# A change to a kernel

A Trainium2 kernel in raw Bass. Each change is traced through the code before it is run; then its result is given, and at the end why.

## The inputs

From the reference program:

~~~python
kernel_name = 'mk_xattn_ffn_d2_seqx_r4_0e161b'
~~~

The reference program's inputs, by name, type and shape:

~~~text
x: float32 [16, 128, 256]
ctx_1024: float32 [16, 128, 256]
mask_Bx1x1xS2_ik0: int32 [16, 1, 1, 128]
L0_xattn_Wq: float32 [256, 256]
L0_xattn_bq: float32 [256]
L0_xattn_Wk: float32 [256, 256]
L0_xattn_bk: float32 [256]
L0_xattn_Wv: float32 [256, 256]
L0_xattn_bv: float32 [256]
L0_xattn_gamma: float32 [256]
L0_xattn_beta: float32 [256]
L0_ffn_Wr: float32 [8, 256]
L0_ffn_br: float32 [8]
L0_ffn_Wl1: float32 [8, 256, 1024]
L0_ffn_bl1: float32 [8, 1024]
L0_ffn_Wl2: float32 [8, 512, 256]
L0_ffn_bl2: float32 [8, 256]
L0_ffn_biases_N: float32 [8]
L1_xattn_Wq: float32 [256, 1024]
L1_xattn_Wk: float32 [256, 1024]
L1_xattn_Wv: float32 [256, 1024]
L1_xattn_Wk_ip: float32 [256, 1024]
L1_xattn_Wv_ip: float32 [256, 1024]
L1_xattn_Wk_ap: float32 [256, 1024]
L1_xattn_Wv_ap: float32 [256, 1024]
L1_xattn_Wo: float32 [1024, 256]
L1_xattn_bo: float32 [256]
L1_xattn_rel_k: float32 [33, 64]
L1_xattn_rel_v: float32 [33, 64]
L1_xattn_alpha: float32 []
L1_xattn_beta: float32 []
L1_ffn_w1: float32 [1024, 256]
L1_ffn_conv_w: float32 [1024, 1, 3]
L1_ffn_conv_b: float32 [1024]
L1_ffn_w2: float32 [256, 1024]
~~~

## The kernel

This version passes the check below. Parts that the changes do not touch are left out, as marked.

~~~python
from contextlib import ExitStack
import itertools
import numpy as np
import concourse.bass as bass
from concourse import mybir
F32 = mybir.dt.float32
BF16 = mybir.dt.bfloat16
I32 = mybir.dt.int32
U32 = mybir.dt.uint32
ALU = mybir.AluOpType
ACT = mybir.ActivationFunctionType
X = mybir.AxisListType.X
P = 128
# ... lines 14 to 34 left out
N_TILES = (NB * P * TOPK + NE * (P - 1)) // P
class Link:
    def __init__(self, eng, sem, per):
        self.eng, self.sem, self.per, self.n, self.base = eng, sem, per, 0, 0
    def begin(self, b):
        self.base, self.n = b * self.per, 0
    def add(self, ins):
        ins.then_inc(self.sem, 1)
        self.n += 1
        assert self.n <= self.per, self.n
        return self.base + self.n
    def wait(self, count):
        apart(self.eng, self.sem, count)
    def __call__(self, ins):
        self.wait(self.add(ins))
    def end(self):
        assert self.n == self.per, (self.n, self.per)
def since(eng, sem, count):
    if isinstance(count, int) and count <= 0:
        return
    eng.wait_ge(sem, count)
def apart(eng, sem, count):
    if not isinstance(count, int):
        count = eng.to_reg(count)
        eng.wait_ge(sem, 1)
    since(eng, sem, count)
def constants():
    c = {}
# ... lines 63 to 69 stand in the diff
    for n, part in enumerate(MASKED_PARTS):
        parts[n::STRIP] = part
    c["masked"] = parts
    e = np.arange(NE, dtype=np.float32)
    c["expert"] = np.tile(e, (P, 1))
    c["list"] = np.tile(e * ROWS_E, (P, 1))
    c["sizes"] = np.tile(np.arange(NB, dtype=np.float32) * P, (P, 1))
    c["upto"] = np.tile((e[None, :] <= e[:, None]).astype(np.float32).reshape(1, -1), (P, 1))
    c["tiles"] = np.tile(np.arange(N_TILES, dtype=np.float32), (P, 1))
    i, j = np.arange(P)[:, None], np.arange(TEXT)[None, :]
    c["behind_band"] = (j - i >= MAXREL).astype(np.float32)
    return c
CONST = constants()
CONST_AT = {}
_at = 0
for _name, _a in CONST.items():
    CONST_AT[_name] = (_at, _at + _a.shape[1])
    _at += _a.shape[1]
CONST_W = _at
def layer0(nc, t, shared):
    with ExitStack() as ctx:
        early, used = shared["early"], [0]
        def sb(name, shape, dt=F32):
            n = int(np.prod(shape[1:]))
            if dt != F32 or used[0] + n > early.shape[1]:
                return ctx.enter_context(nc.sbuf_tensor(name, shape, dt))
            a = early[:, used[0]:used[0] + n]
            used[0] += n
            if len(shape) == 3:
                a = a.rearrange("p (a b) -> p a b", a=shape[1])
            if len(shape) == 4:
                a = a.rearrange("p (a b c) -> p a b c", a=shape[1], b=shape[2])
            return a
# ... lines 103 to 108 left out
        def cst(name):
            a, z = CONST_AT[name]
            return const[:, a:z]
        ident, before, ones = cst("ident"), cst("before"), cst("ones")
# ... lines 113 to 178 left out
        S = [ps(f"a_S{j}", [P, MT0, P]) for j in range(HPT)]
        M = [ps(f"a_M{j}", [P, 512]) for j in range(2)]
        T = [ps(f"a_T{j}", [P, 512]) for j in range(2)]
# ... lines 182 to 225 left out
        def there(b):
            return not isinstance(b, int) or 0 <= b < NB
# ... lines 228 to 242 left out
        def text_store(eng, n, copied, count):
            k, dst, rows, _ = text_part(n)
# ... lines 245 to 247 left out
        def _(sp):
# ... lines 249 to 297 left out
        def _(pool):
# ... lines 299 to 305 left out
            def inverse_std(link, eps, ready, done, b, k):
                apart(pool, ready, b + 1)
# ... lines 308 to 318 left out
            def scatter(b, p):
                apart(pool, g["slot"], b + 1)
# ... lines 321 to 323 left out
            def masks(b, p):
                if not isinstance(b, int) or b > 1:
                    apart(pool, g["s_mm"], b - 1)
                for u in range(2):
                    nc.gpsimd.tensor_scalar(keep[p][:, u, :], mask_in[p][:, :], 0.0, cst("side")[:, u:u + 1], ALU.is_equal, ALU.is_lt)
                nc.gpsimd.tensor_scalar(masked[p][:, :], mask_in[p][:, :], 0.0, cst("masked"), ALU.is_equal, ALU.mult)\
# ... lines 330 to 335 left out
            def steps(b, i, p):
# ... lines 337 to 346 left out
                if there(b - 3):
                    if there(b - 1):
                        apart(pool, g["p_sb"], 4 * (b - 1) + HPT)
# ... lines 350 to 354 left out
        def _(act):
# ... lines 356 to 390 left out
            def attended(b):
                act.wait_ge(g["pv_mm"], b + 1)
                since(act, g["ot_mm"], b)
                nc.scalar.activation(oT[:, :, :], T[0][:, :].rearrange("p (m n) -> p m n", m=MT0), ACT.Copy).then_inc(g["ot_sb"], 1)
            def next_rows(b):
                act.wait_ge(g["t1_mm"], b + 1)
                since(act, g["r_mm"], b)
                nc.scalar.activation(xn1T[:, :, :], T[1][:, 0:D].rearrange("p (c n) -> p c n", c=KD), ACT.Copy).then_inc(g["t1_sb"], 1)
# ... lines 399 to 402 left out
            def text_values(halves):
                for n in halves:
                    k, _, rows, bank = text_part(n)
# ... lines 406 to 443 left out
        def _(pe):
# ... lines 445 to 451 left out
            def strips(out, w, src, tiles, done):
                for m in tiles:
# ... lines 454 to 496 left out
            def attend(b, p):
# ... lines 498 to 500 left out
                for m in range(MT0):
                    for k in range(HPT):
                        strip, side = 2 * (m % 2) + k // 2, 2 * (m // 2) + k % 2
                        ins = nc.tensor.matmul(T[0][k * STRIP:(k + 1) * STRIP, m * P:(m + 1) * P], va[p][:, m * HPT + k, :],
                                               pT[strip][:, side, :], start=True, stop=True, tile_position=(0, k * STRIP))
                ins.then_inc(g["pv_mm"], 1)
            def attention(b):
                pe.wait_ge(g["ot_sb"], b + 1)
                for m in range(MT0):
                    ins = nc.tensor.transpose(T[0][:, m * P:(m + 1) * P], oT[:, m, :], ident)
                ins.then_inc(g["ot_mm"], 1)
            def next_rows(b, p):
                pe.wait_ge(g["xn1"], b + 1)
                since(pe, g["prefix"], b)
                for c in range(KD):
                    ins = nc.tensor.transpose(T[1][:, c * P:(c + 1) * P], xn1[p][:, c * P:(c + 1) * P], ident)
                ins.then_inc(g["t1_mm"], 1)
            def router(b):
# ... lines 519 to 521 left out
                for c in range(KD):
                    ins = nc.tensor.matmul(T[1][:, D:D + NE], xn1T[:, c, :], wr[:, c, :], start=(c == 0), stop=(c == KD - 1))
                ins.then_inc(g["r_mm"], 1)
            def places(b):
                pe.wait_ge(g["chosen"], b + 1)
                nc.tensor.matmul(T[1][:, D + NE:D + 2 * NE], before, chosen[:, :], start=True, stop=True)
                nc.tensor.matmul(T[1][:, D + 2 * NE:D + 3 * NE], ones, chosen[:, :], start=True, stop=True)\
                    .then_inc(g["pos_mm"], 1)
            def text_values(halves):
                for n in halves:
# ... lines 532 to 578 left out
        def _(dve):
# ... lines 580 to 594 left out
            def norm_rows(b, p):
                dve.wait_ge(g["rstd"], b + 1)
                since(dve, g["t_mm"], b - 1)
                nc.vector.tensor_scalar(xn[p][:, :], x_in[p][:, :], agg[:, 0, 0:1], rstd[:, 0, 1:2], ALU.subtract, ALU.mult)\
# ... lines 599 to 602 left out
            def keys(b, p):
# ... lines 604 to 606 left out
                for c in range(KD):
                    ins = nc.vector.scalar_tensor_tensor(kT[:, c, :, :], M[1][:, c * P:(c + 1) * P].unsqueeze(1).to_broadcast([P, 2, P]),
                                                         bk[:, c:c + 1], keep[p][:, :, :], ALU.add, ALU.mult)
# ... lines 610 to 617 left out
            o = T[0][:, :].rearrange("p (h d) -> p h d", h=NH)
# ... lines 619 to 622 left out
            def attention_out(done):
                out.wait(done)
                nc.vector.tensor_tensor(att[:, :, :], o[:, :, 0:DH0], den[:, :].unsqueeze(2).to_broadcast([P, NH, DH0]), ALU.mult)\
# ... lines 626 to 635 left out
            def out_var(done):
                apart(dve, l_out, done)
                nc.vector.bn_aggr(agg[:, 1, :], stat[:, 1, :]).then_inc(g["var1"], 1)
            def rows_scaled(b):
                dve.wait_ge(g["rstd1"], b + 1)
                return out.add(nc.vector.scalar_tensor_tensor(attf, attf, agg[:, 1, 0:1], gamma[:, :], ALU.subtract, ALU.mult))
            def rows_out(b, i, p, done):
                since(dve, s_x1out[p], 16 * i)
                out.wait(done)
                nc.vector.scalar_tensor_tensor(x1[p][:, :], attf, rstd[:, 1, 1:2], x_res[p][:, :], ALU.mult, ALU.add)\
# ... lines 646 to 651 left out
            def rows_normal(b, i, p):
                dve.wait_ge(g["rstd2"], b + 1)
                since(dve, s_sc[p], 32 * i)
                nc.vector.tensor_scalar(xn1[p][:, :], x1[p][:, :], agg[:, 2, 0:1], rstd[:, 2, 1:2], ALU.subtract, ALU.mult)\
                    .then_inc(g["xn1"], 1)
            def choose_score(b):
# ... lines 658 to 660 left out
                return pick.add(nc.vector.tensor_tensor(score[:, :], T[1][:, D:D + NE], br[:, :], ALU.add))
# ... lines 662 to 671 left out
            def choose_hot(b, done):
                pick.wait(done)
                return pick.add(nc.vector.tensor_tensor(hot(b), cst("expert").unsqueeze(1).to_broadcast([P, TOPK, NE]),
# ... lines 675 to 680 left out
            def list_counts(b):
                place.begin(b)
                dve.wait_ge(g["pos_mm"], b + 1)
                done = place.add(nc.vector.tensor_tensor(at_row[:, :], T[1][:, D + NE:D + 2 * NE], base[:, :], ALU.add))
                nc.vector.tensor_tensor(base[:, :], T[1][:, D + 2 * NE:D + 3 * NE], base[:, :], ALU.add).then_inc(g["prefix"], 1)
                return done
            def list_rows(b, done):
                place.wait(done)
                return place.add(nc.vector.tensor_tensor(picked_row[:, :, :], hot(b),
                                                         at_row[:, :].unsqueeze(1).to_broadcast([P, TOPK, NE]), ALU.mult))
# ... lines 691 to 703 left out
            fin(nc.vector.tensor_copy(base[:, :], cst("list")))
# ... lines 705 to 754 left out
            fin(nc.vector.tensor_tensor(count[:, :], base[:, :], cst("list"), ALU.subtract))
            nc.vector.tensor_copy(count_i[:, :], count[:, :]).then_inc(s_count, 1)
            fin(nc.vector.tensor_tensor(cmp16[:, :, :], count[:, :].unsqueeze(2).to_broadcast([P, NE, NB]),
                                        cst("sizes").unsqueeze(1).to_broadcast([P, NE, NB]), ALU.is_gt))
            fin(nc.vector.tensor_reduce(ntile[:, :], cmp16[:, :, :], X, ALU.add))
            fin(nc.vector.tensor_tensor(cmp8[:, :, :], cst("upto").rearrange("p (a b) -> p a b", a=NE),
                                        ntile[:, :].unsqueeze(1).to_broadcast([P, NE, NE]), ALU.mult))
            fin(nc.vector.tensor_reduce(tile_end[:, :], cmp8[:, :, :], X, ALU.add))
            fin(nc.vector.tensor_tensor(tile_start[:, :], tile_end[:, :], ntile[:, :], ALU.subtract))
            fin(nc.vector.scalar_tensor_tensor(shift[:, :], tile_start[:, :], -float(P), cst("list"), ALU.mult, ALU.add))
            fin(nc.vector.tensor_scalar(last[:, :], tile_end[:, NE - 1:NE], -1.0, None, ALU.add))
            fin(nc.vector.tensor_scalar(tt[:, :], cst("tiles"), last[:, 0:1], None, ALU.min))
# ... lines 767 to 770 left out
            fin(nc.vector.tensor_tensor(cmpt[:, :, :], cst("expert").unsqueeze(1).to_broadcast([P, N_TILES, NE]),
                                        te[:, :].unsqueeze(2).to_broadcast([P, N_TILES, NE]), ALU.is_equal))
            fin(nc.vector.tensor_tensor(cmpt[:, :, :], cmpt[:, :, :], shift[:, :].unsqueeze(1).to_broadcast([P, N_TILES, NE]), ALU.mult))
            fin(nc.vector.tensor_reduce(tr[:, :], cmpt[:, :, :], X, ALU.add))
            fin(nc.vector.scalar_tensor_tensor(tr[:, :], tt[:, :], float(P), tr[:, :], ALU.mult, ALU.add))
            nc.vector.tensor_copy(shared["tile_row"][:, :], tr[:, :])
            fin.end()
            for n in range(EARLY_HALVES - 4, EARLY_HALVES - 2):
                k, _, rows, bank = text_part(n)
# ... lines 780 to 782 left out
def experts(nc, t, shared):
    with ExitStack() as ctx:
        def sb(name, shape, dt=F32):
            return ctx.enter_context(nc.sbuf_tensor(name, shape, dt))
# ... lines 787 to 817 left out
        names = "rt_mm rt_sb g_mm u_mm bias_sb w_gate w_up silu hid y_mm y_sb"
# ... lines 819 to 831 left out
        def there(n):
            return not isinstance(n, int) or 0 <= n < N_TILES
        block = ctx.enter_context(nc.Block())
        @block.sync
        def _(sp):
# ... lines 837 to 864 left out
        def _(pool):
# ... lines 866 to 869 left out
        def _(act):
# ... lines 871 to 874 left out
            def activate(n, p):
                since(act, g["hid"], n - 1)
                act.wait_ge(g["bias_sb"], n + 1)
                apart(act, g["g_mm"], n + 1)
                for m in range(KH):
                    ins = nc.scalar.activation(gate[p][:, m, :], G[p][:, m, :], ACT.Silu, bias=bias[p][:, m:m + 1])
                ins.then_inc(g["silu"], 1)
# ... lines 882 to 900 left out
        def _(pe):
# ... lines 902 to 917 left out
            def gates(n, p):
                first_products(n, p, G, 0, g["w_gate"], g["silu"], g["g_mm"])
# ... lines 920 to 941 left out
        def _(dve):
            dve.wait_ge(shared["s_experts"], shared["experts_ready"])
            def combine():
# ... lines 945 to 948 left out
                lk.add(nc.vector.tensor_tensor(chances.rearrange("p (b k) e -> p b k e", b=NB), onehot[:, :, :, :],
                                               shared["escore"][:, :, :].unsqueeze(2).to_broadcast([P, NB, TOPK, NE]), ALU.mult))
                lk(nc.vector.tensor_tensor(shifts, flat, shared["shift"][:, :].unsqueeze(1).to_broadcast([P, NB * TOPK, NE]), ALU.mult))
# ... lines 952 to 957 left out
                lk(nc.vector.tensor_tensor(weights[:, :, :], val, tot.unsqueeze(2).to_broadcast([P, NB, TOPK]), ALU.mult))
                lk.end()
            def bias_columns(n, p, e):
                since(dve, g["silu"], n - 1)
# ... lines 962 to 970 left out
            def hidden(n, p):
                since(dve, g["y_mm"], n - 1)
                dve.wait_ge(g["silu"], n + 1)
                apart(dve, g["u_mm"], n + 1)
                for m in range(KH):
                    ins = nc.vector.scalar_tensor_tensor(hidT[p][:, m, :], U[p][:, m, :], bias[p][:, KH + m:KH + m + 1], gate[p][:, m, :],
                                                         ALU.add, ALU.mult)
# ... lines 978 to 986 left out
            for out_copy in shared["s_text_out"][2:]:
                dve.wait_ge(out_copy, 16 * EARLY_HALVES // TEXT_BANKS)
            combine()
            dve.wait_ge(s_b2, 16)
            def steps(n, i, p):
                nonlocal e_out, e_ahead
                if p == 0:
                    e_out, e_ahead = expert_of(dve, n), expert_of(dve, n + 1) if there(n + 1) else None
                e_next = expert_of(dve, n + 2) if there(n + 2) else None
                if there(n + 2):
                    gate_weights(n + 2, p, e_next)
                if there(n + 1):
                    hidden(n + 1, 1 - p)
                if there(n + 2):
                    up_weights(n + 2, p, e_next)
                    bias_columns(n + 2, p, e_next)
                since(dve, s_out[p], 16 * i)
                apart(dve, g["y_mm"], n + 1)
                nc.vector.tensor_tensor(out[p][:, :], Y[:, :], b2[:, bass.ds(e_out, 1), :].rearrange("p o n -> p (o n)"), ALU.add)\
                    .then_inc(g["y_sb"], 1)
                e_out, e_ahead = e_ahead, e_next
            by_tile(steps)(dve)
HID = 1024
MH = HID // P
# ... lines 1011 to 1016 stand in the diff
INNER = NH * DH1
MT1 = INNER // P
NREL = 2 * MAXREL + 1
NSTEP = NREL - 1
BH = P // NSTEP
BT = NH // BH
STREAMS = [(0, TEXT), (TEXT, TEXT + IMG), (TEXT + IMG, P)]
NS = len(STREAMS)
SCALE1 = 1.0 / DH1 ** 0.5
RELW = P - 1 + TEXT
REL_LO = P - 1 - MAXREL
LAYER1_PARTS = 16
L1_EARLY = ["Wq", "Wk0", "Wk1", "Wk2", "Wv0", "Wv1"]
HS = NH // 2
MS = MT1 // 2
NPAIR = NB // 2
SHORT = [(s, z - a) for s, (a, z) in enumerate(STREAMS) if s]
NSHORT = P - TEXT
NGROUP = 2
BG = NB // NGROUP
ROWS_OF = [z - a for a, z in STREAMS]
VALUE_TILES = [(s, at, min(at + P, NB * ROWS_OF[s])) for s in range(NS) for at in range(0, NB * ROWS_OF[s], P)]
TEXT_TILES = sum(s == 0 for s, _, _ in VALUE_TILES)
FIRST_TILES = TEXT_TILES + 2
# ... lines 1041 to 1054 left out
        self.n, self.bank = 0, 0
# ... lines 1056 to 1065 left out
        self.n, self.bank = n + 1, 1 - k
        return n, k
class Front:
# ... lines 1069 to 1090 left out
    def inverse_std(self, pool, b):
        nc, rstd, agg, lk = self.nc, self.rstd, self.agg, Link(pool, self.l_pool, 2)
        since(pool, self.g["xn"], b)
        apart(pool, self.g["var"], b + 1)
# ... lines 1095 to 1097 left out
        nc.gpsimd.tensor_scalar(rstd[:, 2:3], agg[:, 0:1], rstd[:, 1:2], -1.0, ALU.mult, ALU.mult).then_inc(self.g["rstd"], 1)
    def whole_rows(self, pool, b, p):
        apart(pool, self.g["rnd"], b + 1)
# ... lines 1101 to 1120 left out
    def units(self, dve, b, p):
# ... lines 1122 to 1126 left out
        lk(nc.vector.tensor_scalar(self.unit1[p][:, :], self.peak1[:, :], FLOOR, 1.0 / LEVELS, ALU.max, ALU.mult))
        since(dve, self.g["rnd"], b)
        nc.vector.reciprocal(self.inv1[:, :], self.unit1[p][:, :]).then_inc(self.g["inv1"], 1)
def attention1(nc, t, shared):
    with ExitStack() as ctx:
        def sb(name, shape, dt=F32):
            return ctx.enter_context(nc.sbuf_tensor(name, shape, dt))
# ... lines 1134 to 1139 left out
        def cst(name):
            a, z = CONST_AT[name]
            return const[:, a:z]
        ident = cst("ident")
# ... lines 1144 to 1150 left out
        relT = {n: sb(f"c_rel{n}T", [P, NREL]) for n in "kv"}
# ... lines 1152 to 1157 left out
        taps = sb("c_taps", [P, MH, 3])
# ... lines 1159 to 1162 left out
        two = range(2)
        wf, wunit = [weights[f"Wk{s}"].rearrange("p k n -> p (k n)") for s, _ in SHORT], shared["ffn_unit"]
# ... lines 1165 to 1188 left out
        value_c = {0: text_c, **{s: [short_c[s][:, c, :] for c in range(KD)] for s, _ in SHORT}}
# ... lines 1190 to 1199 left out
        S = ps("c_S", [P, NH, P])
        T = [ps(f"c_T{k}", [P, 512]) for k in two]
# ... lines 1202 to 1236 left out
        W = [(relT["k"][:, :], t["L1_relk"]), (relT["v"][:, :], t["L1_relv"]),
             (steps_v[:, :], t["L1_relv_rows"]), (first_row[:, :], t["L1_relv_first"].partition_broadcast(P)), (bo[:, :], t["L1_bo"].partition_broadcast(P)),
             (alphas[:, :], t["L1_alphas"].partition_broadcast(P)),
             (taps[:, :, :], t["L1_conv_w"].rearrange("(m p) k -> p m k", p=P))]
        W_READY = 16 * len(W)
        def sheared(d, at, step, parts, width):
            part, head, _ = d.ap
# ... lines 1244 to 1254 left out
        def there(b):
            return not isinstance(b, int) or b < NB
# ... lines 1257 to 1262 left out
        def _(sp):
# ... lines 1264 to 1272 left out
            def rel_in(b, i, p):
                for h in two:
                    apart(sp, s_relout[h], 16 * (b + 1))
                since(sp, g["s_sub"], 2 * (b - 1))
                sp.dma_start(bias[p][:, :, :], sheared(rel_d[p], P - 1, -1, P, TEXT)).then_inc(s_relin[p], 16)
            def prob_out(b, i, p):
                apart(sp, g["soft"], 2 * b + 2)
# ... lines 1280 to 1300 left out
            sp.dma_start(wf[0].rearrange("p (k n) -> p k n", k=KD), t["L1_w1T"].rearrange("(k p) n -> p k n", p=P)).then_inc(s_ffn, 16)
            sp.dma_start(wf[1].rearrange("p (k n) -> p k n", k=MH), t["L1_w2T"].rearrange("(k p) n -> p k n", p=P)).then_inc(s_ffn, 16)
# ... lines 1303 to 1314 left out
            apart(sp, g["filled"], TURNS_AHEAD)
            for q in two:
                load_context(2 + q, q)
            def steps(b, i, p, first, last):
                if there(b + 3):
                    apart(sp, g["x2"], b + 2)
                    load(b + 3, 1 - p)
                if p == 1 and there(b + 1):
                    apart(sp, g["s_mm"], 2 * b + 2)
                    for q in two:
                        load_keys(b + 1 + q, q)
                if not first and there(b + 1):
                    apart(sp, g["pv_mm"], 4 * b)
                    load_values(b + 1, 1 - p)
                if p == 1 and there(b + 3):
                    apart(sp, g["filled"], Turns.at(i, 1) + TO_KEYS)
# ... lines 1331 to 1348 left out
        def _(pool):
            lk = Link(pool, l_pool, 1)
            def pick_rows(b, i, p):
                apart(pool, s_pick[p], 32 * i)
                nc.gpsimd.tensor_copy(pick[p][:, :], shared["tile_rows"][:, bass.ds(b, 1), :].rearrange("p o k -> p (o k)"))\
                    .then_inc(g["pick"], 1)
            def gather(b, p):
                apart(pool, g["x2"], b - 1)
                apart(pool, g["pick"], b + 1)
# ... lines 1358 to 1360 left out
            def inverse_std(b, p):
                apart(pool, g["var"], b + 1)
# ... lines 1363 to 1367 left out
                since(pool, g["x3"], b - 1)
                nc.gpsimd.tensor_tensor(x2b[p][:, :], x2[p][:, :], bo[:, :], ALU.add).then_inc(g["x2b"], 1)
            def normalise(b, p, h):
                hs = slice(h * HS, (h + 1) * HS)
                pool.wait_ge(g["share"], 2 * b + h + 1)
                for s, (a, z) in enumerate(STREAMS):
                    ins = nc.gpsimd.tensor_tensor(soft[p][:, hs, a:z], soft[p][:, hs, a:z],
                                                  share[:, s, hs].unsqueeze(2).to_broadcast([P, HS, z - a]), ALU.mult)
                ins.then_inc(g["soft"], 1)
            def tails(b, p):
                pool.wait_ge(g["soft"], 2 * b + 2)
                since(pool, g["bandv"], b)
                nc.gpsimd.tensor_tensor(far[:, :, :], soft[p][:, :, 0:TEXT],
                                        cst("behind_band").unsqueeze(1).to_broadcast([P, NH, TEXT]), ALU.mult).then_inc(g["tails"], 1)
            nc.gpsimd.memset(feed.round_up[:, :], ROUND).then_inc(feed.s_round, 1)
            for p in two:
                pick_rows(p, 0, p)
                gather(p, p)
            for h in two:
                nc.gpsimd.memset(relw[h][:, :, 0:REL_LO + 1], 0.0).then_inc(s_clear, 1)
            nc.gpsimd.memset(relk[:, :], 0.0).then_inc(s_clear, 1)
            inverse_std(0, 0)
            pick_rows(2, 1, 0)
            gather(2, 0)
            inverse_std(1, 1)
# ... lines 1393 to 1399 stand in the diff
                if there(b + 2):
                    inverse_std(b + 2, p)
                if there(b + 3):
                    pick_rows(b + 3, i + 1 + p, 1 - p)
                    gather(b + 3, 1 - p)
                for h in range(2):
                    normalise(b, p, h)
                tails(b, p)
            by_batch(steps)(pool)
            for q in two:
                feed.inverse_std(pool, q)
            feed.whole_rows(pool, 0, 0)
        @block.scalar
        def _(act):
            turns = Turns()
            def empty(dst, view, **kw):
                n, k = turns.next()
                act.wait_ge(g["filled"], n + 1)
                nc.scalar.activation(dst, view(T[k]), ACT.Copy, **kw).then_inc(g["emptied"], 1)
            def parts(m):
                return lambda bank: bank[:, :].rearrange("p (m n) -> p m n", m=m)
            def projected(dst, tiles):
                for a, z in tiles:
                    n = 2 * (z - a)
                    empty(dst[:, a:z, :, 0:TEXT].rearrange("p m q n -> p (m q) n"),
                          lambda bank: bank[:, 0:n * TEXT].rearrange("p (m n) -> p m n", m=n))
            def queries(p, halves):
                for u in halves:
                    empty(qT[p][:, u * MS:(u + 1) * MS, :], parts(MS), scale=SCALE1)
            def short_keys():
                def step(u, first):
                    for k in two:
# ... lines 1432 to 1437 left out
                        for h in range(NGROUP):
                            apart(act, g["emptied"], m * NGROUP + h + 1)
# ... lines 1440 to 1445 left out
            def values(tiles):
                for k in tiles:
# ... lines 1448 to 1455 left out
            def windows(b, i, p, halves, at):
                lo, hi = REL_LO + 1, REL_LO + NREL
                for h in halves:
# ... lines 1459 to 1461 left out
                    r, w = T[k][:, 0:HS * NSTEP].rearrange("p (h r) -> p h r", h=HS), relw[h]
# ... lines 1463 to 1542 left out
        def _(pe):
            pe.wait_ge(shared["s_layer1"], 16 * LAYER1_PARTS)
            turns = Turns()
            def turn():
                n, k = turns.next()
                since(pe, g["emptied"], n - 1)
                return n, T[k]
            def taken(n):
                pe.wait_ge(g["emptied"], n + 1)
            def transposes(parts):
                n, bank = turn()
# ... lines 1554 to 1557 left out
            def short_keys():
                for m in range(MT1):
                    for h in range(NGROUP):
                        _, bank = turn()
# ... lines 1562 to 1569 left out
            def values(tiles):
                for s, a, z in tiles:
                    for w in two:
                        n, bank = turn()
# ... lines 1574 to 1580 left out
            def projected(weight):
                for first_tile, end in PAIR_TILES:
                    n, bank = turn()
# ... lines 1584 to 1589 left out
            def queries(n_rows):
                taken(n_rows)
                for u in two:
                    n, bank = turn()
# ... lines 1594 to 1601 left out
            def distances(p):
                for u in two:
                    n, bank = turn()
# ... lines 1605 to 1667 left out
            nc.tensor.matmul(O[0][:, 0, 0:2], cst("ones"), wsum[:, :], start=True, stop=True).then_inc(s_total, 1)
# ... lines 1669 to 1717 left out
        def _(dve):
# ... lines 1719 to 1721 left out
            def rows(b, i, p):
# ... lines 1723 to 1726 left out
                front(nc.vector.scalar_tensor_tensor(x_in[p][:, :], picked[p][0][:, :], w[0], x_in[p][:, :], ALU.mult, ALU.add))
                since(dve, g["x2b"], b - 1)
                nc.vector.scalar_tensor_tensor(x2[p][:, :], picked[p][1][:, :], w[1], x_in[p][:, :], ALU.mult, ALU.add)\
# ... lines 1730 to 1734 left out
            def rows_normal(b, p):
                dve.wait_ge(g["rstd"], b + 1)
                nc.vector.tensor_scalar(xn[p][:, :], x2[p][:, :], agg[p][:, 0:1], rstd[p][:, 1:2], ALU.subtract, ALU.mult)\
# ... lines 1738 to 1764 left out
            def shares(b, p, h):
# ... lines 1766 to 1773 left out
                nc.vector.tensor_tensor(share[:, :, hs], share[:, :, hs], coef[:, :, hs], ALU.mult).then_inc(g["share"], 1)
# ... lines 1775 to 1806 left out
            link(nc.vector.tensor_scalar(wunit[:, :], O[0][:, 0, 0:2], 1.0 / W_N, FLOOR, ALU.mult, ALU.max))
            link(nc.vector.reciprocal(wscale[:, :], wunit[:, :]))
            for k in two:
                link(nc.vector.tensor_scalar(wf[k], wf[k], wscale[:, k:k + 1], ROUND, ALU.mult, ALU.add))
# ... lines 1811 to 1834 left out
def feed_forward(nc, t, shared, out):
    with ExitStack() as ctx:
        def sb(name, shape, dt=F32):
            return ctx.enter_context(nc.sbuf_tensor(name, shape, dt))
# ... lines 1839 to 1844 left out
        def cst(name):
            a, z = CONST_AT[name]
            return const[:, a:z]
        ident = cst("ident")
        two = range(2)
        wunit, tap = shared["ffn_unit"], shared["tap"]
        w1, w2 = (w.rearrange("p (k n) -> p k n", k=k) for w, k in zip(shared["ffn"], (KD, MH)))
        ident_b = sb("d_ident", [P, P], BF16)
        cbias = sb("d_cbias", [P, MH])
# ... lines 1854 to 1859 left out
        hp = [sb(f"d_hp{p}", [P, MH, P + 2]) for p in two]
        act_h = [sb(f"d_act{p}", [P, MH // 2, P, 2]) for p in two]
        whole = sb("d_whole", [P, MH, P])
        top = sb("d_top", [P, P])
        peak2, unit2, inv2 = sb("d_peak2", [P, 1]), sb("d_unit2", [P, 1]), sb("d_inv2", [P, 1])
        gi = sb("d_gi", [P, MH, P], BF16)
        step = [sb(f"d_step{p}", [P, 1]) for p in two]
        res = [sb(f"d_res{p}", [P, D]) for p in two]
        H = ps("d_H", [P, MH, P])
        CV = [ps(f"d_CV{k}", [P, 512]) for k in range(4)]
        Y = ps("d_Y", [P, 512])
        R = ps("d_R", [P, 4, P])
        XT, (R1, R2, TT) = R[:, 0, :].bitcast(BF16), (R[:, k, :] for k in range(1, 4))
        s_w = sem("d_weights")
        s_pad = sem("d_pad")
        s_id = sem("d_id")
        l_out = sem("dl_out")
        s_res = [sem(f"d_res{p}") for p in two]
        s_out = [sem(f"d_out{p}") for p in two]
        names = "xt_sb row1_sb h_mm h cv_mm silu top tt_mm unit2 inv2 row2_mm row2_sb scaled rounded gi step y_mm y_sb y"
        g = {**front.g, **{n: sem("d_" + n) for n in names.split()}}
        def by_batch(steps):
            def run(eng):
                for b in range(-3, 4):
                    steps(b, b // 2, b % 2)
                with eng.Fori(2, NB // 2 - 3) as i:
                    for p in range(2):
                        steps(i * 2 + p, i, p)
                for b in range(NB - 6, NB + 2):
                    steps(b, b // 2, b % 2)
            return run
        def there(b):
            return not isinstance(b, int) or 0 <= b < NB
        def ahead(b):
            return isinstance(b, int) and b == 0
# ... lines 1895 to 1901 stand in the diff
            def load_residual(b, p):
                since(sp, g["y"], b - 1)
                sp.dma_start(x_res[p][:, :], rows_of(t["x3"], b)).then_inc(s_res[p], 16)
            def store(b, p):
                sp.wait_ge(g["y"], b + 1)
                sp.dma_start(rows_of(out, b), res[p][:, :]).then_inc(s_out[p], 16)
            front.load(sp, 2, 0)
            sp.dma_start(cbias[:, :], t["L1_conv_b"]).then_inc(s_w, 16)
            def steps(b, i, p):
                if there(b + 6):
                    front.load(sp, b + 6, p)
                if there(b):
                    load_residual(b, p)
                if there(b - 2):
                    store(b - 2, p)
            by_batch(steps)(sp)
            for p in two:
                sp.wait_ge(s_out[p], 16 * (NB // 2))
        @block.gpsimd
        def _(pool):
            def output_step(b, p):
                apart(pool, g["unit2"], b + 1)
                nc.gpsimd.tensor_scalar(step[p][:, :], unit2[:, :], wunit[:, 1:2], None, ALU.mult).then_inc(g["step"], 1)
            def output(b, i, p):
                pool.wait_ge(g["y_sb"], b + 1)
                pool.wait_ge(s_res[p], 16 * (i + 1))
                nc.gpsimd.tensor_tensor(res[p][:, :], res[p][:, :], x_res[p][:, :], ALU.add).then_inc(g["y"], 1)
            nc.gpsimd.tensor_copy(ident_b[:, :], ident).then_inc(s_id, 1)
            for p in two:
                nc.gpsimd.memset(hp[p][:, :, 0:1], 0.0).then_inc(s_pad, 1)
                nc.gpsimd.memset(hp[p][:, :, P + 1:P + 2], 0.0).then_inc(s_pad, 1)
            def steps(b, i, p):
                if there(b + 3) and not ahead(b + 3):
                    front.whole_rows(pool, b + 3, 1 - p)
                if there(b - 2):
                    output(b - 2, i - 1, p)
                if there(b):
                    output_step(b, p)
                if there(b + 5):
                    front.inverse_std(pool, b + 5)
            by_batch(steps)(pool)
        @block.scalar
        def _(act):
            def rows_sb(b):
                act.wait_ge(g["row1_mm"], b + 1)
                since(act, g["h_mm"], b)
                nc.scalar.activation(xiT[:, :, :], XT.rearrange("p (k n) -> p k n", k=KD), ACT.Copy).then_inc(g["xt_sb"], 1)
            def steps_sb(b):
                act.wait_ge(g["row1_mm"], b + 1)
                since(act, g["h"], b)
                nc.scalar.activation(row1[:, :], R1, ACT.Copy, scale=wunit[:, 0:1]).then_inc(g["row1_sb"], 1)
            def activate(b, p, half):
                if isinstance(b, int) and b == 0 and half == 0:
# ... lines 1955 to 1961 stand in the diff
                act.wait_ge(g["row2_mm"], b + 1)
                since(act, g["scaled"], b)
                nc.scalar.activation(row2[:, :], R2, ACT.Copy).then_inc(g["row2_sb"], 1)
            def whole_columns(b, p):
                act.wait_ge(g["scaled"], b + 1)
                since(act, g["gi"], b)
                nc.scalar.activation(whole[:, :, :].rearrange("p (a u) n -> p a u n", u=2),
                                     act_h[p][:, :, :, :].rearrange("p a n u -> p a u n"), ACT.Identity, bias=round_up[:, 0:1]).then_inc(g["rounded"], 1)
            def output(b, i, p):
                act.wait_ge(g["y_mm"], b + 1)
                since(act, s_out[p], 16 * i)
                act.wait_ge(g["step"], b + 1)
                nc.scalar.activation(res[p][:, :], Y[:, 0:D], ACT.Copy, scale=step[p][:, 0:1]).then_inc(g["y_sb"], 1)
            def steps(b, i, p):
                if there(b - 1):
                    scales_sb(b - 1)
                if there(b + 2):
                    rows_sb(b + 2)
                    steps_sb(b + 2)
                if there(b + 3) and not ahead(b + 3):
                    front.rounded(act, b + 3)
                if there(b - 2):
                    output(b - 2, i - 1, p)
                if there(b - 1):
                    whole_columns(b - 1, 1 - p)
                if there(b + 1):
                    activate(b + 1, 1 - p, 0)
                if there(b + 4):
                    front.normal(act, b + 4, p)
                if there(b + 1):
                    activate(b + 1, 1 - p, 1)
            by_batch(steps)(act)
        @block.tensor
        def _(pe):
            pe.wait_ge(s_id, 1)
            def transposes(b, p):
                pe.wait_ge(g["xi"], b + 1)
                if there(b - 3):
                    pe.wait_ge(g["unit2"], b - 2)
                else:
                    since(pe, g["row1_sb"], b)
                for c in range(KD):
                    ins = nc.tensor.transpose(XT[:, c * P:(c + 1) * P], xi[p][:, c * P:(c + 1) * P], ident_b[:, :])
                ins.then_inc(g["xt_mm"], 1)
                nc.tensor.matmul(R1, unit1[p][:, 0:1].to_broadcast([P, P]), ident, start=True, stop=True).then_inc(g["row1_mm"], 1)
            def hidden(b):
                pe.wait_ge(g["xt_sb"], b + 1)
                since(pe, g["h"], b)
                for m in range(MH):
                    for c in range(KD):
                        ins = nc.tensor.matmul(H[:, m, :], w1[:, c, m * P:(m + 1) * P], xiT[:, c, :], start=(c == 0), stop=(c == KD - 1))
                ins.then_inc(g["h_mm"], 1)
            def convolve(b, p, half):
                if half == 0:
# ... lines 2016 to 2026 stand in the diff
                pe.wait_ge(g["top"], b + 1)
                if there(b + 2):
                    pe.wait_ge(g["row1_sb"], b + 3)
                else:
                    pe.wait_ge(g["row2_sb"], b)
                nc.tensor.transpose(TT, top[:, :], ident).then_inc(g["tt_mm"], 1)
            def scales(b):
                pe.wait_ge(g["inv2"], b + 1)
                nc.tensor.matmul(R2, inv2[:, 0:1].to_broadcast([P, P]), ident, start=True, stop=True).then_inc(g["row2_mm"], 1)
            def output(b):
                pe.wait_ge(g["gi"], b + 1)
                since(pe, g["y_sb"], b)
                for m in range(MH):
                    ins = nc.tensor.matmul(Y[:, 0:D], gi[:, m, :], w2[:, m, :], start=(m == 0), stop=(m == MH - 1))
                ins.then_inc(g["y_mm"], 1)
            def steps(b, i, p):
                if there(b + 1):
                    convolve(b + 1, 1 - p, 0)
                if there(b + 2):
                    hidden(b + 2)
                if there(b):
                    highest(b)
                if there(b + 1):
                    convolve(b + 1, 1 - p, 1)
                if there(b + 3):
                    transposes(b + 3, 1 - p)
                if there(b):
                    scales(b)
                if there(b - 1):
                    output(b - 1)
            by_batch(steps)(pe)
        @block.vector
        def _(dve):
            out_l = Link(dve, l_out, 1)
            def hidden(b, p):
                dve.wait_ge(g["h_mm"], b + 1)
                dve.wait_ge(g["row1_sb"], b + 1)
                since(dve, g["cv_mm"], 2 * (b - 1))
                nc.vector.tensor_tensor(hp[p][:, :, 1:P + 1], H[:, :, :], row1[:, :].unsqueeze(1).to_broadcast([P, MH, P]), ALU.mult)\
                    .then_inc(g["h"], 1)
            def highest(b, p):
                dve.wait_ge(g["silu"], 2 * b + 2)
                since(dve, g["tt_mm"], b)
                nc.vector.tensor_reduce(top[:, :], act_h[p][:, :, :, :].rearrange("p a n u -> p n a u"), mybir.AxisListType.XY, ALU.max, apply_absolute_value=True)\
                    .then_inc(g["top"], 1)
            def scales(b, p):
                out_l.begin(b)
                dve.wait_ge(g["tt_mm"], b + 1)
                out_l(nc.vector.tensor_reduce(peak2[:, :], TT, X, ALU.max))
                since(dve, g["step"], b)
                nc.vector.tensor_scalar(unit2[:, :], peak2[:, :], FLOOR, 1.0 / LEVELS, ALU.max, ALU.mult).then_inc(g["unit2"], 1)
                dve.wait_ge(g["unit2"], b + 1)
                since(dve, g["row2_mm"], b)
                nc.vector.reciprocal(inv2[:, :], unit2[:, :]).then_inc(g["inv2"], 1)
            def scaled(b, p):
                dve.wait_ge(g["row2_sb"], b + 1)
                nc.vector.tensor_tensor(act_h[p][:, :, :, :], act_h[p][:, :, :, :],
                                        row2[:, :].unsqueeze(1).unsqueeze(3).to_broadcast([P, MH // 2, P, 2]), ALU.mult)\
                    .then_inc(g["scaled"], 1)
            def whole_columns(b, p):
                dve.wait_ge(g["rounded"], b + 1)
                since(dve, g["y_mm"], b)
                nc.vector.tensor_scalar(gi[:, :, :], whole[:, :, :], -ROUND, LEVELS, ALU.add, ALU.min).then_inc(g["gi"], 1)
            dve.wait_ge(s_pad, 4)
            def steps(b, i, p):
                if there(b - 1):
# ... lines 2093 to 2113 left out
def build(nc, t, out, phases="ABC"):
    with ExitStack() as ctx:
        def sb(name, shape, dt=F32):
            return ctx.enter_context(nc.sbuf_tensor(name, shape, dt))
        shared = {
            "const": sb("const", [P, CONST_W]),
            "mhalf": sb("mhalf", [P, 1]),
            "onehot": sb("onehot", [P, NB, TOPK, NE]),
            "escore": sb("escore", [P, NB, NE]),
            "shift": sb("shift", [P, NE]),
# ... lines 2124 to 2141 left out
            n = len(L1_EARLY) * size // LAYER1_PARTS
            eng.dma_start(shared["early"][:, bass.ds(part * n, n)], t["L1_early"][:, bass.ds(part * n, n)]).then_inc(shared["s_layer1"], 16)
        shared["load_layer1"] = load_layer1
        shared["b2"] = shared["early"][:, len(L1_EARLY) * size:].rearrange("p (e d) -> p e d", e=NE)
        t["lists"] = nc.dram_tensor("expert_lists", (NE * ROWS_E, D), F32, kind="Internal").ap()
        t["expert_out"] = nc.dram_tensor("expert_out", (N_TILES * P, D), F32, kind="Internal").ap()
        t["x1"] = nc.dram_tensor("rows_after_attention", (NB, P, D), F32, kind="Internal").ap()
        t["x3"] = nc.dram_tensor("rows_after_attention_1", (NB, P, D), F32, kind="Internal").ap()
        t["values"] = [nc.dram_tensor(f"values{s}", (NB * n, INNER), F32, kind="Internal").ap() for s, n in enumerate(ROWS_OF)]
        t["prob_rows"] = [nc.dram_tensor(f"prob_rows{p}", (P, NH, BANDW), F32, kind="Internal").ap() for p in range(2)]
        with ExitStack() as moe:
            for name, shape in (("w1", [P, NE, KD, 2 * HE]), ("w2", [P, NE, KH, D]), ("b1", [P, NE, 2 * KH])):
                shared[name] = moe.enter_context(nc.sbuf_tensor("moe_" + name, shape, F32))
            def load_experts(eng, e, half):
                s = shared["s_experts"]
                def one(a):
                    return a[bass.ds(e, 1)]
                rows = slice(half * P, (half + 1) * P)
                eng.dma_start(shared["w1"][:, bass.ds(e, 1), half, :], one(t["L0_Wl1"])[:, rows].rearrange("e p n -> p e n")).then_inc(s, 16)
                ks = slice(half * KH // 2, (half + 1) * KH // 2)
                eng.dma_start(shared["w2"][:, bass.ds(e, 1), ks, :].rearrange("p o k n -> p (o k) n"),
                              one(t["L0_Wl2"])[:, half * HE // 2:(half + 1) * HE // 2].rearrange("e (k p) n -> p (e k) n", p=P)).then_inc(s, 16)
            shared["experts_ready"] = 16 * 4 * NE
            shared["load_experts"] = load_experts
            layer0(nc, t, shared)
# ... lines 2167 to 2182 stand in the diff
    early = {"Wq": L1_xattn_Wq, "Wk0": L1_xattn_Wk, "Wk1": L1_xattn_Wk_ip, "Wk2": L1_xattn_Wk_ap, "Wv0": L1_xattn_Wv, "Wv1": L1_xattn_Wv_ip}
    return {
        "L1_early": np.stack([early[n].reshape(KD, P, INNER) for n in L1_EARLY]).transpose(2, 0, 1, 3).reshape(P, -1),
        "L1_Wv0": L1_xattn_Wv, "L1_Wv2": L1_xattn_Wv_ap, "L1_Wo": L1_xattn_Wo, "L1_bo": L1_xattn_bo,
# ... lines 2187 to 2194 stand in the diff
           L0_ffn_biases_N, **layer1_inputs):
    c = np.ascontiguousarray
    arrays = {
        "x": x, "ctx": ctx_1024, "mask": mask_Bx1x1xS2_ik0.reshape(NB, P),
        "L0_wqT": c(L0_xattn_Wq.T), "L0_wkT": c(L0_xattn_Wk.T), "L0_wvT": c(L0_xattn_Wv.T),
        "L0_wrT": c(L0_ffn_Wr.T),
        "L0_bq": L0_xattn_bq.reshape(KD, P).T, "L0_bk": L0_xattn_bk.reshape(KD, P).T, "L0_bv": L0_xattn_bv,
        "L0_gamma": L0_xattn_gamma, "L0_beta": L0_xattn_beta, "L0_br": L0_ffn_br, "L0_pick_bias": L0_ffn_biases_N,
        "L0_Wl1": L0_ffn_Wl1,
        "L0_bl1T": L0_ffn_bl1.reshape(NE, 2 * KH, P).transpose(2, 0, 1).reshape(P, -1), "L0_Wl2": L0_ffn_Wl2, "L0_bl2": L0_ffn_bl2,
        "ctxT": np.stack([transposed_context(a) for a in ctx_1024]),
        "text_ctxT": transposed_context(ctx_1024[:, :TEXT]),
        **{f"short_ctxT{s}": transposed_context(ctx_1024[:, a:z]) for s, (a, z) in enumerate(STREAMS) if s},
        "const": np.concatenate(list(CONST.values()), axis=1),
    }
    arrays.update(layout1(**layer1_inputs))
    return {n: c(a) for n, a in arrays.items()}
def kernel(**inputs):
    import concourse.bacc as bacc
    from concourse.bass_utils import run_bass_kernel_spmd
    nc = bacc.Bacc("TRN2", target_bir_lowering=False, num_devices=1)
    arrays = layout(**{n: np.asarray(a) for n, a in inputs.items()})
    t = {n: nc.dram_tensor("in_" + n, a.shape, mybir.dt.from_np(a.dtype), kind="ExternalInput").ap() for n, a in arrays.items()}
    out = nc.dram_tensor("out", (NB, P, D), F32, kind="ExternalOutput").ap()
    build(nc, t, out)
    result = run_bass_kernel_spmd(nc, [{"in_" + n: a for n, a in arrays.items()}], core_ids=[0])
    return result.results[0]["out"]
~~~

## The check

Each version is built for the chip and then run in the instruction-level simulator with its race detector on. The run must end, and the outputs must be finite and agree with the reference within bounds. A version can fail by a data race, a semaphore race, a deadlock, NaN or inf, wrong values, a read of memory that it has not written, or a refusal by the build. The simulator fills memory that was never written with NaN and refuses most reads of bytes that still belong to an earlier tile.

## Change 1, to the kernel above

~~~diff
--- before.py
+++ after.py
@@ -63,7 +63,7 @@
     c["ident"] = np.eye(P, dtype=np.float32)
     c["before"] = np.triu(np.ones((P, P), np.float32), 1)
     c["ones"] = np.ones((P, P), np.float32)
-    c["halves"] = np.concatenate([np.eye(P // 2, dtype=np.float32)] * 2)
+    c["quarters"] = np.concatenate([np.eye(P // 4, dtype=np.float32)] * 4)
     row = np.arange(P)
     c["side"] = np.stack([row % STRIP // DH0 == u for u in range(2)], axis=1).astype(np.float32)
     parts = np.zeros((P, 1), np.float32)
@@ -1011,6 +1011,7 @@
 W_N = D * HID
 LEVELS = 127.0
 HALF = P // 2
+QUART = P // 4
 FLOOR = 1e-5
 ROUND = 1.5 * 2.0 ** 23
 DH1 = 64
@@ -1393,7 +1394,7 @@
             pool.wait_ge(s_w, W_READY)
             for m in range(MH):
                 for k in range(3):
-                    nc.gpsimd.tensor_scalar(shared["tap"][:, m, k, :], cst("halves"), taps[:, m, k:k + 1], None, ALU.mult)
+                    nc.gpsimd.tensor_scalar(shared["tap"][:, m, k, :], cst("quarters"), taps[:, m, k:k + 1], None, ALU.mult)
             pool.wait_ge(s_folded, 1)
             def steps(b, i, p, first, last):
                 residual(b, p)
@@ -1895,7 +1896,7 @@
         def rows_of(d, b):
             return d[bass.ds(b, 1)].rearrange("o p d -> (o p) d")
         def tiles_of(half):
-            return [(half * 2 + u + cross * MH // 2, cross, CV[half * 2 + cross][:, u * P:(u + 1) * P]) for u in two for cross in two]
+            return [(half * 4 + r, CV[r][:, half * P:(half + 1) * P]) for r in range(4)]
         block = ctx.enter_context(nc.Block())
         @block.sync
         def _(sp):
@@ -1955,7 +1956,7 @@
                     act.wait_ge(s_w, 16)
                 act.wait_ge(g["cv_mm"], 2 * b + half + 1)
                 since(act, g["rounded"], b - 1)
-                for m, _, region in tiles_of(half):
+                for m, region in tiles_of(half):
                     ins = nc.scalar.activation(act_h[p][:, m // 2, :, m % 2], region, ACT.Silu, bias=cbias[:, m:m + 1])
                 ins.then_inc(g["silu"], 1)
             def scales_sb(b):
@@ -2016,11 +2017,12 @@
                     pe.wait_ge(g["h"], b + 1)
                 apart(pe, g["silu"], 2 * (b - 1) + half + 1)
                 tiles = tiles_of(half)
-                for u, k in itertools.product(two, range(3)):
-                    for m, cross, region in tiles[2 * u:2 * u + 2]:
-                        for a in two:
-                            r, c = a * HALF, (a ^ cross) * HALF
-                            ins = nc.tensor.matmul(region[c:c + HALF, :], tap[r:r + HALF, m, k, :], hp[p][r:r + HALF, m, k:k + P],
+                for k in range(3):
+                    for turn in range(4):
+                        m = half * 4 + turn
+                        for a in range(4):
+                            r, c = a * QUART, (a + turn) % 4 * QUART
+                            ins = nc.tensor.matmul(tiles[a][1][c:c + QUART, :], tap[r:r + QUART, m, k, :], hp[p][r:r + QUART, m, k:k + P],
                                                    start=(k == 0), stop=(k == 2), tile_position=(r, c))
                 ins.then_inc(g["cv_mm"], 1)
             def highest(b):
@@ -2167,16 +2169,16 @@
             release_semaphores(nc, shared)
             experts(nc, t, shared)
         shared["ffn"] = [sb(f"ffn_w{k}", [P, W_N // P], BF16)[:, :] for k in range(2)]
-        shared["tap"] = sb("ffn_tap", [P, MH, 3, HALF])
+        shared["tap"] = sb("ffn_tap", [P, MH, 3, QUART])
         shared["ffn_unit"] = sb("ffn_unit", [P, 2])
         shared["front"] = Front(nc, t, shared, sb)
         layer1(nc, t, shared, out)
 def transposed_context(a):
     a = a.reshape(-1, KD, P).transpose(2, 1, 0)
     return a.reshape(P, -1)
-def crossed_halves(a):
-    a = a.reshape(2, MH // 2, 2, HALF, -1)
-    return np.stack([a[0], a[1][:, ::-1]]).reshape(HID, -1)
+def turned_quarters(a):
+    a = a.reshape(2, 4, 4, QUART, -1)
+    return np.stack([[[a[h, (c - r) % 4, r] for c in range(4)] for r in range(4)] for h in range(2)]).reshape(HID, -1)
 def layout1(L1_xattn_Wq, L1_xattn_Wk, L1_xattn_Wv, L1_xattn_Wk_ip, L1_xattn_Wv_ip, L1_xattn_Wk_ap, L1_xattn_Wv_ap, L1_xattn_Wo,
             L1_xattn_bo, L1_xattn_rel_k, L1_xattn_rel_v, L1_xattn_alpha, L1_xattn_beta, L1_ffn_w1, L1_ffn_conv_w, L1_ffn_conv_b,
             L1_ffn_w2):
@@ -2187,8 +2189,8 @@
         "L1_relk": np.concatenate([L1_xattn_rel_k.T] * 2), "L1_relv": np.concatenate([L1_xattn_rel_v.T] * 2),
         "L1_relv_rows": np.concatenate([L1_xattn_rel_v[1:]] * BH), "L1_relv_first": L1_xattn_rel_v[0],
         "L1_alphas": np.stack([L1_xattn_alpha, L1_xattn_beta]),
-        "L1_w1T": L1_ffn_w1.T, "L1_w2T": crossed_halves(L1_ffn_w2.T), "L1_conv_w": L1_ffn_conv_w.reshape(HID, 3),
-        "L1_conv_b": crossed_halves(L1_ffn_conv_b).reshape(MH, P).T,
+        "L1_w1T": L1_ffn_w1.T, "L1_w2T": turned_quarters(L1_ffn_w2.T), "L1_conv_w": L1_ffn_conv_w.reshape(HID, 3),
+        "L1_conv_b": turned_quarters(L1_ffn_conv_b).reshape(MH, P).T,
     }
 def layout(x, ctx_1024, mask_Bx1x1xS2_ik0, L0_xattn_Wq, L0_xattn_bq, L0_xattn_Wk, L0_xattn_bk, L0_xattn_Wv, L0_xattn_bv,
            L0_xattn_gamma, L0_xattn_beta, L0_ffn_Wr, L0_ffn_br, L0_ffn_Wl1, L0_ffn_bl1, L0_ffn_Wl2, L0_ffn_bl2,
~~~

### Trace

**Step 1. The hunks in order.**
- `constants`: `c["halves"]` [P, 64] becomes `c["quarters"]` [P, 32], so CONST_W shrinks by 32 columns.
- `QUART = P // 4` = 32 is added.
- Pool tap loop: `shared["tap"][:, m, k, :]` is filled from `cst("quarters")`.
- `tiles_of(half)`: returned four (m, cross, region) over banks CV[2·half] and CV[2·half+1]. It now returns four (m, region) over CV[0..3], columns half·128 to half·128+127.
- ACT `activate`: unpacks two fields, with the same waits `cv_mm` and `rounded` and the same increment `silu`.
- PE `convolve`: 64×64 array tiles become 32×32, with 16 positions per tap. Its waits are unchanged.
- `shared["tap"]` shrinks to [P, MH, 3, 32].
- `crossed_halves` becomes `turned_quarters`, applied to L1_w2T and L1_conv_b.

**Step 2. Constant and tap.** `np.concatenate([np.eye(32)] * 4)` is [128, 32], with row r holding a one at column r % 32. CONST_AT and the host "const" array both derive from CONST, so offsets stay consistent. The Pool operation has a [128, 32] source, a [128, 32] destination and a [128, 1] scalar, all in SBUF, which GpSimd may access. Row r of `tap[:, m, k, :]` then holds taps[r, m, k] on the local diagonal of its quadrant. The writer precedes layer 1's feed-forward as before, under the same name. Any other use of "halves" would be in left-out lines; none is printed.

**Step 3. Does the permutation agree with the host?** Take half 0, turn 1, a = 3. The source is m = 1, rows 96 to 127. Column tile c = (3+1)%4·32 = 0, bank tiles[3] = CV[3], columns 0 to 127. Region m' = 3 at output quadrant 0 therefore holds source tile 1, quadrant 3. The host has h = 0, r = 3, c = 0: `a[0, (0-3)%4, 3]` = a[0, 1, 3]. This agrees.

A middle case is half 1, turn 2, a = 1: m = 6, c = 96, m' = 5. The host gives a[1, (3-1)%4, 1] = a[1, 2, 1], tile 6, quadrant 1. The last case, half 1, turn 3, a = 3, has m = 7, c = 64, m' = 7; the host gives a[1, (2-3)%4 = 3, 3]. Both agree.

The bias of shape (1024,) reshapes to (2, 4, 4, 32, 1) and back to (8, 128).T, which fits `cbias[:, m:m+1]`. `act_h` is indexed by m', and `whole` restores m' order for the `w2` tiles. The values line up.

**Step 4. Operands and accumulation within one half.** Stationary operand [32, 32] at partition r, moving operand [32, 128] at r, output 32 partitions at c; `tile_position=(r, c)` matches the start partitions, all multiples of 32. For each k, the pair (bank a, quadrant c) is written exactly once, by turn (c−a)%4. k = 0 has start, k = 2 has stop. The Trainium skill (PSUM page) says a first matmul clears written bits over the whole bank on the quadrants it touches. With k outermost, all starts of one half precede its k = 1 products, and no (bank, quadrant) starts twice in that half. The sums are sound.

Do different row tiles share a bank? Row tile a always goes to CV[a], so concurrent row tiles use four distinct banks. That concern is closed by `tiles[a][1]`.

**Step 5. Do later starts harm earlier data?** Half 1 starts in CV[a] after half 0's products. It clears bits, not data, and half 0's group is already complete. Half 0's values in columns 0 to 127 survive. Addresses are disjoint as well: columns 0..127 against 128..255.

**Step 6. Who reads the banks while PE writes the other half?** Before the change, half 0 lived in CV[0], CV[1] and half 1 in CV[2], CV[3]. Now both halves occupy all four. The waits are
`apart(pe, g["silu"], 2 * (b - 1) + half + 1)` on PE and
`act.wait_ge(g["cv_mm"], 2 * b + half + 1)` on ACT.

First trip, steps(-1): PE runs `convolve(0, 1 - p, 0)` and its last matmul raises cv_mm to 1. PE then runs `hidden(1)`, waiting for xt_sb ≥ 2 and h ≥ 1. `highest(-1)` is skipped. Next comes `convolve(0, ·, 1)`, whose silu count is 2·(−1)+1+1 = 0, so `since` returns without a wait. PE writes CV[0..3], columns 128..255, all quadrants.

On ACT, steps(-1) issues `rows_sb(1)` and `steps_sb(1)`, then `activate(0, ·, 0)` as soon as cv_mm ≥ 1, reading CV[0..3], columns 0..127, all 128 partitions. xt_sb = 2 is raised before activate(0,0) in ACT's order, and h = 1 comes from DVE for block 0. Neither shows that activate(0,0) has finished. Nothing orders this read with PE's half-1 writes.

**Step 7. A middle trip, in case another wait covers it.** For b = 10, PE's convolve(11, 1) needs silu ≥ 22, which is activate(10, 1). Before it, `highest(10)` waits for top ≥ 11, implying silu ≥ 22, and row1_sb ≥ 13, from `steps_sb(12)`, which ACT issues ahead of activate(11, 0). `hidden(12)` needs xt_sb ≥ 13 and h ≥ 12, neither fed by silu 23. Activate(11, 0) is therefore still unordered with convolve(11, 1).

The other direction: convolve(12, 0) needs silu ≥ 23, which is activate(11, 0). Between convolve(11, 1) and it lie `transposes(13)` (unit2 ≥ 11), `scales(10)` (inv2 ≥ 11) and `output(9)` (gi ≥ 10). None depends on activate(11, 1), which raises silu to 24. The read of columns 128..255 can overlap the write of columns 0..127 in the same banks. For the last block, convolve(NB−1, 1) against activate(NB−1, 0) has the same gap.

**Step 8. Do disjoint columns excuse it?** No. The Trainium skill's PSUM page says that a TensorE write and a ScalarE read in the same bank and 32-partition quadrant at once collide, even at disjoint columns, and that guarding must be by bank × quadrant. Here every quadrant of each bank is on both sides. The neighbouring code treats its shared bank R that way: `highest` waits for `row1_sb` before writing TT, though the columns differ from R1.

**Step 9. Remaining places.** `hp[p]` reuse: DVE waits for cv_mm ≥ 2(b−1), both halves of block b−2, as before. The increment sits on the last matmul, and matmuls complete in program order. No semaphore count changes. Memory only shrinks.

**Step 10. Weighing.** Values, shapes and permutation hold. The fault is the bank sharing: half 1's matmuls and half 0's Silu reads touch CV[0..3] in the same quadrants with no ordering wait, from block 0 on and in every block. The expected report is a PSUM bank conflict between PE and ACT on a CV bank.

Verdict before the run: it fails with a data race (chance of passing: 7 in 100).

### Result

The version failed with a data race.

~~~text
PsumBankConflict: PSUM bank conflict (core 0): Activation READ(d_CV0) and the earlier PE WRITE(d_CV0) both use PSUM bank 2, partitions 0-31, and nothing orders them: the earlier instruction is PE instruction #3902 and engine Activation is only synchronized with PE instructions through #3885.
Prior Instruction I-10107 :  PE Matmult out=[dt.float32@d_CV0_set+128:[[512, 32], [1, 128]]] in=[dt.float32@d_hp0_set+520:[[1040, 32], [1, 128]], dt.float32@ffn_tap_set+384:[[768, 32], [1, 32]]] start_tensor_calc=True stop_tensor_calc=False tile_size=(32, 32) tile_position=(0, 0) 
Current Instruction I-9603 : ACT Activation wait:S[d_cv_mm]>=1 out=[dt.float32@d_act0_set:[[1024, 128], [2, 128]]] in=[dt.float32@d_CV0_set:[[512, 128], [1, 128]], dt.float32@d_cbias_set:[[8, 128], [1, 1]], 1, 0] func=ActivationFunctionType.Silu 
~~~

## Trying a fix

Step 6 found this fault. ACT I-9603, `activate(0, ·, 0)` behind `cv_mm>=1`, reads d_CV0; PE I-10107 (#3902), the first matmul of `convolve(0, ·, 1)`, writes from column 128. Activation is synchronized only through #3885. Each half must therefore await the preceding half's `silu`.

~~~diff
--- before.py
+++ after.py
@@ -2016,5 +2016,5 @@
                 if half == 0:
                     pe.wait_ge(g["h"], b + 1)
-                apart(pe, g["silu"], 2 * (b - 1) + half + 1)
+                apart(pe, g["silu"], 2 * b + half)
                 tiles = tiles_of(half)
                 for k in range(3):
~~~

`convolve(b, half)` now waits for all 2b + half earlier `silu` increments, so both directions in step 7 are ordered and every bank and quadrant is covered. The new risk is deadlock: `activate(b, 0)` needs the first half, `hidden` and earlier work, all issued before the second `convolve`; `highest` already awaited `activate(b - 1, 1)`. Left-out vector and `Front` lines likely keep that order. No PSUM or semaphore count grows, so passing is likely. Chance of passing: 90 in 100.

The patched version passed the check.

The pass confirms that waiting for `2 * b + half` Silu batches orders both directions on the CV banks, and that no deadlock arises; the forecast only guessed at the left-out vector and `Front` lines. PE issues `highest(b - 1)` after `convolve(b, 0)`, so that wait did not by itself clear the first half's new wait of a deadlock; the pass does. The patched version was not run on a chip. The patch cures the fault and keeps the 32×32 tiles. It gives up the overlap of each half's products with the Silu reads of the half before.

## Why change 1 failed

The deciding rule, on the Trainium skill's PSUM page, is that two engines may not access one bank × quadrant at once, even at disjoint columns. Before the change, `CV[half * 2 + cross]` gave each half its own two banks, so the old wait, one block back, was enough.

A chip can be harmed too, where the two accesses meet in time: the page measured error 1004 and wrong read data for such pairs.

The trace in hindsight. The forecast before the run was right. Step 6 decided it, and step 8 supplied the disjoint-column rule. Step 6 is loose in calling steps(-1) the first trip: `by_batch` starts at b = -3, and steps(-1) is the third call and the first that convolves. The forward direction in step 7 recounts correctly (22, 13, 13, 12).

The reverse direction in step 7 is unsupported. "None depends on activate(11, 1)" covers `transposes(13)`, `scales(10)` and `output(9)`, but `transposes(13)` also waits for xi ≥ 14, whose producer is left out, and `convolve(12, 0)` also waits for h ≥ 13. DVE raises that in `hidden(12)`. If DVE issues `highest(11)` first, which waits for silu ≥ 24, the gap closes. DVE's step order is left out, so that second conflict rests on unseen lines, and no run showed it.

The patched version waits for silu ≥ 24 before `convolve(12, 0)`, so it lacks that gap in any case. Its pass also settles the permutation of step 3 in the simulator.

To carry over. When a change spreads PE outputs that used to have their own PSUM banks over banks shared by column range, recheck each wait between PE and the reading engine by bank × quadrant, starting with the first trip, where counts of zero or less wait for nothing.
